# Relative-position attention and MLP block, then a Fourier-filter and MLP block

A Trainium2 kernel in raw Bass, and a series of changes to it. Each change is traced through the code, then its result is given.

The kernel writes one instruction stream per engine and orders the streams only with counting semaphores. Six chunks of 384 tokens are normalised and projected to queries, keys and values, and relative-position operands are built as 32 tiles in four stage sets, then stored to `rel_d`. Twelve heads follow, each with 54 score steps on the tensor engine; row maxima, their transposes and the output transposes pass through a ring of three PSUM banks interleaved with those steps. The sync queue loads the next operands behind counts of `s_ps`, while Pool copies values and splits the MLP weights into a high and a low part. Projection, MLPs, the Fourier transform and its inverse then run chunk by chunk, with the filter between the transforms in five groups.

## The inputs

The reference program's inputs, by name, type and shape:

~~~text
x: float32 [1, 48, 48, 192]
L0_conv_qkv_w: float32 [192, 576]
L0_conv_qkv_b: float32 [576]
L0_conv_proj_w: float32 [192, 192]
L0_conv_proj_b: float32 [192]
L0_conv_rel_pos_h: float32 [95, 16]
L0_conv_rel_pos_w: float32 [95, 16]
L0_conv_ln1_g: float32 [192]
L0_conv_ln1_b: float32 [192]
L0_conv_ln2_g: float32 [192]
L0_conv_ln2_b: float32 [192]
L0_conv_mlp_w1: float32 [192, 768]
L0_conv_mlp_b1: float32 [768]
L0_conv_mlp_w2: float32 [768, 192]
L0_conv_mlp_b2: float32 [192]
L1_conv_g1: float32 [192]
L1_conv_be1: float32 [192]
L1_conv_g2: float32 [192]
L1_conv_be2: float32 [192]
L1_conv_w1: float32 [8, 24, 24, 2]
L1_conv_b1: float32 [8, 24, 2]
L1_conv_w2: float32 [8, 24, 24, 2]
L1_conv_b2: float32 [8, 24, 2]
L1_conv_fc1_w: float32 [192, 768]
L1_conv_fc1_b: float32 [768]
L1_conv_fc2_w: float32 [768, 192]
L1_conv_fc2_b: float32 [192]
~~~

## The kernel

This version passes the check below. Parts that the changes do not touch are left out, as marked.

~~~python
from contextlib import ExitStack
import concourse.bass as bass
from concourse import mybir
F32 = mybir.dt.float32
F16 = mybir.dt.float16
ALU = mybir.AluOpType
ACT = mybir.ActivationFunctionType
AX = mybir.AxisListType.X
ds = bass.ds
S = 48
N = S * S
C = 192
C2 = C // 2
NH = 12
HD = C // NH
SCALE = HD ** -0.5
T = 96
NT = N // T
CT = 4
NC = NT // CT
CW = CT * T
HID = 4 * C
HM = HID // 128
KT = N // 128
QW = 2 * CW
NQ = N // QW
STEPS = NQ * KT
GS = STEPS // NQ
MP = 5
MW = 464
GT = KT // NQ
GU = GT * MP
LEAD = 15
H3 = 3
OR = 6
OT = S // OR
KF = S // 2 + 1
NB = 8
BS = C // NB
R3 = S // 3
NV = 9
QR = 3 * HD + 4 * R3
LAM = 0.01
KG = 5
G = KF // KG
EPS = 1e-5
WS = 256.0
def chunks(body):
    for c in range(NC):
        body(c, c + 1 < NC)
def wait_used(eng, sem, count):
    if not (isinstance(count, int) and count <= 0):
        eng.wait_ge(sem, count)
def norm_chunk(dve, nc, src, stats, mv, rstd, dst, sem, n, dst_free, beside_root=lambda: None):
    dve.nop(nofuse=True)
    for t in range(CT):
# ... lines 57 to 63 left out
    dve.wait_ge(sem["mean"], n + 1)
    nc.vector.tensor_scalar(rstd[:, 0, :], mv[:, :, 1], EPS, None, ALU.add).then_inc(sem["var"], 1)
    beside_root()
    dve.wait_ge(sem["rstd"], n + 1)
# ... lines 68 to 72 left out
def norm_root(pool, nc, rstd, sem, n):
    pool.wait_ge(sem["var"], n + 1)
    nc.gpsimd.tensor_tensor(rstd[:, 1, :], rstd[:, 0, :], rstd[:, 2, :], ALU.pow).then_inc(sem["rstd"], 1)
def build(nc, d, out):
    ctx = ExitStack()
    with ctx:
        def sb(name, shape, dt=F32, where=ctx):
            return where.enter_context(nc.sbuf_tensor(name, shape, dt))
        def sem(name):
            return ctx.enter_context(nc.semaphore(name))
        def norm_sems(name):
            return {k: sem(f"{name}_{k}") for k in ("stats", "mean", "var", "rstd", "out")}
        kq_d = nc.dram_tensor("kq_d", (2, 2, C, N), F16).ap()
        qw_d = nc.dram_tensor("qw_d", (2, C, N), F16).ap()
        rel_d = nc.dram_tensor("rel_d", (2, NH, S, 2, N), F16).ap()
        m_d = nc.dram_tensor("m_d", (2, QW), F16).ap()
        u1_d = nc.dram_tensor("u1_d", (S, 2, KF, C), F32).ap()
        x3_d = nc.dram_tensor("x3_d", (N, C), F32).ap()
        u2_d = nc.dram_tensor("u2_d", (S, 2, KF, C), F32).ap()
# ... lines 92 to 181 left out
        ps = ctx.enter_context(nc.psum_tensor("ps", [128, 8, 512], F32))
# ... lines 183 to 209 left out
        k_out = [sem("k_out0"), sem("k_out1")]
        q_rows_out = [sem("q_rows_out0"), sem("q_rows_out1")]
        qw_ok = sem("qw_ok")
        kqw_out = [sem("kqw_out0"), sem("kqw_out1")]
        qh_in = [sem(f"qh_in{i}") for i in range(NC // 2)]
        qw_in = sem("qw_in")
        op_ps = sem("op_ps")
        op_hi = sem("op_hi")
        op_lo = sem("op_lo")
        q_out = [sem("q_out0"), sem("q_out1")]
        q_first = sem("q_first")
        q_rest = sem("q_rest")
        onehot_k_in = [sem("onehot_k_in0"), sem("onehot_k_in1")]
        onehot_c_in = [sem("onehot_c_in0"), sem("onehot_c_in1")]
        c_in = [sem("c_in0"), sem("c_in1")]
        k_in = [sem("k_in0"), sem("k_in1")]
        qv_in = [sem("qv_in0"), sem("qv_in1")]
        wk_ok = sem("wk_ok")
        rel_pair = sem("rel_pair")
        v_one = sem("v_one")
        at_one = sem("at_one")
        v_in = sem("v_in")
        unit_ps = sem("unit_ps")
        unit_ok = sem("unit_ok")
        mx_red = sem("mx_red")
        m_out = sem("m_out")
        s_ps = sem("s_ps")
        p_ok = sem("p_ok")
# ... lines 238 to 283 left out
        NCONST = [0]
        FIRST = 16 * 5
        def load(eng, dst, src):
            eng.dma_start(dst, src, allow_slow_non_contiguous=True).then_inc(consts, 16)
            NCONST[0] += 16
        def load_weights(eng):
            load(eng, w_proj[C2:C2 + 1, 1, :], d["L0_conv_proj_b"].rearrange("(o c) -> o c", o=1))
            load(eng, w_proj[0:C2, :, :], d["L0_conv_proj_w"].rearrange("(k p) n -> p k n", p=C2))
            for i, bu in enumerate(("L0_conv_mlp_b1", "L1_conv_fc1_b")):
                load(eng, b_up[i][:, :], d[bu].rearrange("(m p) -> p m", p=128))
            load(eng, gain[1][:, :], d["L0_conv_ln2_g"].rearrange("(k p) -> p k", p=C2))
            load(eng, shift[1][:, :], d["L0_conv_ln2_b"].rearrange("(k p) -> p k", p=C2))
            load(eng, gain[2][:, :], d["L1_conv_g2"].rearrange("(k p) -> p k", p=C2))
            load(eng, shift[2][:, :], d["L1_conv_be2"].rearrange("(k p) -> p k", p=C2))
            for i, nm in enumerate(("L0_conv_mlp_b2", "L1_conv_g1", "L1_conv_be1", "L1_conv_fc2_b")):
                load(eng, rows[:, i, :], d[nm].rearrange("(o c) -> o c", o=1).to_broadcast([128, C]))
        def load_transforms(eng):
            load(eng, dft_w[:, :], d["c_dft_w"])
            load(eng, idft_w[:, :], d["c_idft_w"])
            load(eng, dft_h[:, :, :], d["c_dft_h"])
            load(eng, f_b1[:, :, :].rearrange("p r k -> p (r k)"), d["f_b1"].rearrange("r (k p) -> p (r k)", p=C2))
            for r in range(2):
                load(eng, f_b2[r * S:(r + 1) * S, :], d["f_b2"][r:r + 1, :].to_broadcast([S, C]))
        def load_filters(eng, layer):
            eng.wait_ge(fw_zero, 1)
            for b in range(NB):
                p0 = (b % 4) * BS
                load(eng, f_w[p0:p0 + BS, layer, b // 4, :, p0:p0 + BS],
                     d["f_w"][layer, :, b].rearrange("r k o -> k r o"))
        def wait_consts(eng):
            eng.wait_ge(consts, ALL_CONSTS)
        ALL_CONSTS = 16 * (2 + 4 + 2 + 4 + 3 + 1 + 2 + 2 * NB)
        assert GU * 6 == 2 * GS * 5
        GROUP_K = LEAD % 5 + 5
        ROW_STORES = 16 * 4
        def units(first, last):
            at = {x: [] for x in range(2 * STEPS)}
            for x in range(2 * STEPS):
                k = x // 6 * 5 + x % 6 + LEAD
                if x % 6 < 5:
                    if not (last and k // GU >= NQ - 1):
                        at[x].append(("max", k // GU + 1, k % GU))
                elif k % GU == GROUP_K and not (last and k // GU >= NQ):
                    at[x].append(("mt", k // GU, 0))
            for q in range(NQ):
                if not (first and q == 0):
                    at[2 * q * GS + 11].append(("out", q - 1, 0))
            return at
        def chunk_of(x, c):
            return x[:, ds(c, 1), :, :, :].rearrange("p o k l t -> p (o k) l t")
        def is_at(n, head):
            return isinstance(n, int) and n == head
        def units_of(n):
            return units(is_at(n, 0), is_at(n, NH - 1))
        def flat(n):
            return [u for x in range(2 * STEPS) for u in units_of(n)[x]]
        before = [("max", 0, k) for k in range(GU)] + [("max", 1, k) for k in range(LEAD)]
        before.insert(GU + 1, ("mt", 0, 0))
        U_HEAD = len(flat(1))
        U_ALL = len(before) + len(flat(0)) + (NH - 2) * U_HEAD + len(flat(NH - 1)) + 1
        PAIRS = STEPS // 2
        def units_before(n):
            return len(before) + (0 if is_at(n, 0) else n * U_HEAD - 1)
        def units_to(n, kind, group):
            return units_before(n) + [u[:2] for u in flat(n)].index((kind, group)) + 1
        FREE_BANK = 2
        M_STEP = 13
        def ring_slot(n, p, u):
            if is_at(n, NH - 1) and flat(n)[u][:2] == ("out", 1):
                return FREE_BANK
            return (len(before) + (0 if is_at(n, 0) else p * U_HEAD - 1) + u) % RING
        def s4(p, s):
            return (p * STEPS + s) % 4
        RING = 3
        assert U_HEAD % RING == 0 and MW * (MP - 1) < N <= MW * MP <= 512 * MP
        POOL_TILES = 4
        AT_SLOT, PROJECT_SLOT, NORM_SLOT = 64, 72, 92
        OP_ORDER = [(s, i) for tiles in (range(5), range(5, OT)) for s in (0, 2) for i in tiles]
        OP_ORDER += [(s, i) for s in (1, 3) for i in range(OT)]
        STAGE_OF = (0, 2, 1, 3)
        def op_done(s, i):
            return OP_ORDER.index((s, i)) + 1
        def operand_tiles(s, i):
            b = 2 * (OP_ORDER.index((s, i)) % 4)
            if s % 2 == 0:
                o = [x[:, :, i * OR * S:(i + 1) * OR * S].rearrange("p n (b y) -> p b n y", b=2) for x in stage[STAGE_OF[s]]]
                return o, ps[0:2 * S, b:b + 2, 0:9 * S].rearrange("p b (n y) -> p b n y", n=H3)
            o = [x[:, :, :].rearrange("p n (h w) -> p (n h) w", w=S)[:, :, i * OR:(i + 1) * OR]
                 .rearrange("p x (b y) -> p x b y", b=2) for x in stage[STAGE_OF[s]]]
            return o, ps[0:2 * S, b:b + 2, 0:9 * S].rearrange("p b (y x) -> p x b y", y=3)
        @block.sync
        def _(sp):
            def load_x(c):
                wait_used(sp, ln1["out"], c - 1)
                sp.dma_start(xin2[c % 2][:, :, :], x_t[:, c * CT:(c + 1) * CT, :]).then_inc(x_in[c % 2], 16)
# ... lines 379 to 384 left out
            def load_q_rows(c2):
                for c in (2 * c2, 2 * c2 + 1):
                    sp.wait_ge(q_rows_out[c % 2], 32 * (c // 2 + 1))
                load_q96(0, c2)
            def load_q_columns(c2):
                for c in (2 * c2, 2 * c2 + 1):
                    sp.wait_ge(kqw_out[c % 2], 32 * (c // 2 + 1))
                load_q96(1, c2)
            def first(dst, src):
                sp.dma_start(dst, src, allow_slow_non_contiguous=True).then_inc(first_in, 16)
# ... lines 395 to 429 left out
            sp.dma_start(sel[:, :, :], d["c_sel"]).then_inc(sel_in, 16)
            def load_c(n, p, step=None):
                parts = [(qc[p][0:HD, :], kq_d[1, 0:1, ds(n * HD, HD), :]),
                         (kc[p][0:HD, :], kq_d[0, 0:1, ds(n * HD, HD), :])]
                for ab in range(2):
                    parts.append((qc[p][HD + ab * S:HD + (ab + 1) * S, :], rel_d[ab, ds(n, 1), :, 0, :]))
                for i, (dst, src) in enumerate(parts):
                    if step is not None:
                        sp.wait_ge(s_ps, step + i)
                    sp.dma_start(dst, src.rearrange("o p t -> (o p) t")).then_inc(c_in[p], 16)
            def load_k(n, p, step=None):
                for r, part in enumerate((0, 0, 1)):
                    if step is not None:
                        sp.wait_ge(s_ps, step + r)
                    sp.dma_start(ka[r * HD:(r + 1) * HD, p, :],
                                 kq_d[0, part:part + 1, ds(n * HD, HD), :].rearrange("o p t -> (o p) t"))\
                      .then_inc(k_in[p], 16)
            def load_qv(n, q, b, step=None):
                def rows(ab, i):
                    return rel_d[ab, ds(n, 1), i * R3:(i + 1) * R3, :, q * QW:(q + 1) * QW]\
                        .rearrange("o r h t -> (r h) o t").to_broadcast([2 * R3, 3, QW])
                v3 = qv[:, b, :, :].rearrange("p (i j) t -> p i j t", j=3)
                parts = [(qv[r * HD:(r + 1) * HD, b, :, :],
                          kq_d[1, part:part + 1, ds(n * HD, HD), q * QW:(q + 1) * QW]
                          .rearrange("o p t -> p o t").to_broadcast([HD, NV, QW]))
                         for r, part in enumerate((0, 1, 0))]
                for i in range(3):
                    r = 3 * HD
                    parts.append((v3[r:r + 2 * R3, i, :, :], rows(0, i)))
                    r += 2 * R3
                    parts.append((v3[r:r + 2 * R3, :, i, :], rows(1, i)))
                for i, (dst, src) in enumerate(parts):
                    if step is not None:
                        wait_used(sp, s_ps, step + i)
                    sp.dma_start(dst, src).then_inc(qv_in[b], 16)
            def m_through_dram(n, p, q, count):
                b = (p + q) % 2
                sp.wait_ge(unit_ok, count)
                sp.dma_start(m_d[b].rearrange("(k t) -> k t", t=128), mneg[:, :]).then_inc(m_out, 16)
                sp.wait_ge(m_out, 16 * (n * NQ + q + 1))
                sp.dma_start(qv[QR:QR + 1, b, :, :],
                             m_d[b:b + 1, :].unsqueeze(1).to_broadcast([1, NV, QW])).then_inc(qv_in[b], 16)
            def period(n, p):
                last = is_at(n, NH - 1)
                for q in range(1, NQ):
                    step = n * STEPS + (q - 1) * GS
                    load_qv(n, q, (p + q) % 2, step)
                    m_through_dram(n, p, q, units_to(n, "mt", q))
                    if q == 1 and not last:
                        load_k(n + 1, 1 - p, step + M_STEP)
                    if q == 2 and not last and not is_at(n, NH - 2):
                        load_c(n + 2, p, step + M_STEP)
                    if is_at(n, 0):
                        load_mlp(q - 1, step + M_STEP + 3)
                    if is_at(n, 1) and q == 1:
                        load_weights(sp)
                    if is_at(n, 1) and q == 2:
                        load_transforms(sp)
                    if is_at(n, 2):
                        load_filters(sp, q - 1)
                if last:
                    return
                load_qv(n + 1, 0, 1 - p, n * STEPS + (NQ - 1) * GS)
                m_through_dram(n + 1, 1 - p, 0, units_to(n, "mt", NQ))
            def store_rel(s, cols=slice(0, N), i0=0, i1=H3, done=None):
                first_head = 2 * H3 * (s // 2)
                heads = rel_d[s % 2, first_head + 2 * i0:first_head + 2 * i1]
                for hl in range(2):
                    sp.dma_start(heads[:, :, hl, cols].rearrange("(i e) r t -> (e r) i t", e=2),
                                 stage[STAGE_OF[s]][hl][:, i0:i1, cols]).then_inc(done or q_out[s // 2], 16)
            def onehot_c(p):
                sp.dma_start(kc[p][HD:HD + 2 * S, :], d["c_onehot_c"]).then_inc(onehot_c_in[p], 16)
            def onehot_k(p):
                for k in range(2):
                    for h in range(2):
                        r = 3 * HD + 2 * R3 * k + h
                        sp.dma_start(ka[r:r + 2 * R3 - 1:2, p, :], d["c_onehot"][(2 * k + h) * R3:(2 * k + h + 1) * R3, :])\
                          .then_inc(onehot_k_in[p], 16)
                sp.dma_start(ka[QR:QR + 1, p, :], d["c_onehot"][4 * R3:4 * R3 + 1, :]).then_inc(onehot_k_in[p], 16)
            def load_first_c():
                for dst, src in ((qc, kq_d[1]), (kc, kq_d[0])):
                    sp.dma_start(dst[0][0:HD, :], src[0, 0:HD, :]).then_inc(c_in[0], 16)
            onehot_c(0)
            for c in range(2):
                sp.wait_ge(k_out[c], 32 * NC // 2)
            load_first_c()
            sp.wait_ge(op_lo, op_done(0, 3))
            store_rel(0, slice(0, N // 2))
            sp.wait_ge(op_lo, op_done(0, OT - 1))
            sp.dma_start(qc[0][HD:HD + S, :], stage[0][0][0:S, 0, :]).then_inc(c_in[0], 16)
            store_rel(0, slice(N // 2, N))
            sp.wait_ge(op_lo, op_done(1, OT - 1))
            sp.dma_start(qc[0][HD + S:HD + 2 * S, :], stage[2][0][0:S, 0, :]).then_inc(c_in[0], 16)
            store_rel(1, i0=0, i1=1, done=q_first)
            sp.wait_ge(q_out[0], ROW_STORES)
            sp.wait_ge(c_in[0], 64)
            load_k(0, 0)
            onehot_k(0)
            sp.wait_ge(q_first, 32)
            load_qv(0, 0, 0)
            store_rel(1, i0=1, done=q_rest)
            store_rel(2, slice(0, N // 2))
            store_rel(2, slice(N // 2, N))
            sp.wait_ge(op_lo, op_done(3, OT - 1))
            store_rel(3)
            onehot_k(1)
            sp.wait_ge(q_rest, 32)
            sp.wait_ge(q_out[1], ROW_STORES + 32)
            onehot_c(1)
            load_c(1, 1)
            def load_mlp(i, step):
                up, dn = (("L0_conv_mlp_w1", "L0_conv_mlp_w2"), ("L1_conv_fc1_w", "L1_conv_fc2_w"))[i]
                sp.wait_ge(s_ps, step)
                sp.dma_start(w_up_f[i][:, :, :], d[up].rearrange("(k p) n -> p k n", p=C2)).then_inc(w_mlp_in, 16)
                sp.wait_ge(s_ps, step + 2)
                sp.dma_start(w_dn_f[i][:, :, :], d[dn].rearrange("(k p) n -> p k n", p=128)).then_inc(w_mlp_in, 16)
            def two_periods(i):
                period(2 * i, 0)
                period(2 * i + 1, 1)
            for i in range(NH // 2 - 1):
                two_periods(i)
            period(NH - 2, 0)
            period(NH - 1, 1)
            def load_xr(c):
                wait_used(sp, x1_ok, c)
                sp.dma_start(xin[:, :, :], x_t[:, ds(c * CT, CT), :]).then_inc(xr_in, 16)
            u1_t = u1_d.rearrange("(t a) r k c -> (a r k) t c", a=2)
            u2_t = u2_d.rearrange("(t a) r k c -> (a r k) t c", a=2)
            def store_u1(c):
                sp.wait_ge(u_ok, c + 1)
                sp.dma_start(u1_t[:, ds(c * CT, CT), :], u_sb[:, :, :]).then_inc(u_out, 16)
# ... lines 561 to 569 left out
            def f_load(g):
                for r in range(2):
                    sp.dma_start(f_in[r * S:(r + 1) * S, g % 2, :, :],
                                 u1_d[:, r, ds(g * KG, KG), :]).then_inc(f_in_ok[g % 2], 16)
# ... lines 574 to 586 left out
            def load_u2(c):
                wait_used(sp, iw_ps, c)
                sp.dma_start(u_sb[:, :, :], u2_t[:, ds(c * CT, CT), :]).then_inc(u2_in, 16)
# ... lines 590 to 613 left out
        def _(pool):
            nc.gpsimd.memset(rstd[:, 2, :], -0.5).then_inc(exponent, 1)
            pool.wait_ge(exponent, 1)
            for i in range(2):
# ... lines 618 to 620 left out
            pool.wait_ge(ones_row, 1)
            nc.gpsimd.memset(f_w[:, :, :, :, :], 0.0).then_inc(fw_zero, 1)
            def columns_first(c):
                wait_used(pool, kqw_out[c % 2], 32 * (c // 2))
                for i in range(2):
                    pool.wait_ge(kq_lo, 4 * c + 3 + i)
                    nc.gpsimd.tensor_copy(khlw[:, c % 2, i, :, :].rearrange("p l (w h) -> p l w h", w=S),
                                          khl[:, c % 2, 2 + i, :, :].rearrange("p l (h w) -> p l w h", w=S))\
                      .then_inc(qw_ok, 1)
# ... lines 630 to 632 left out
            pool.wait_ge(ln1["rstd"], 2)
            nc.gpsimd.memset(mask[4 * HD:6 * HD, 2:3], -1.0).then_inc(halves, 1)
            pool.wait_ge(halves, 1)
            nc.gpsimd.tensor_copy(half_of[:, 1:2], mask[:, 0:1])
            nc.gpsimd.tensor_scalar(half_of[:, 0:1], mask[:, 0:1], -1.0, 1.0, ALU.mult, ALU.add).then_inc(halves, 1)
            for c in range(NC):
                if c + 2 < NC:
                    norm_root(pool, nc, rstd, ln1, c + 2)
                columns_first(c)
            pool.wait_ge(op_ps, 4 * OT)
            pool.wait_ge(q_first, 32)
            pool.wait_ge(q_rest, 32)
            nc.gpsimd.memset(v_ext[:, :, :, HD:HD + 1], 1.0)
            nc.gpsimd.memset(v_ext[:, :, :, HD + 1:32], 0.0).then_inc(v_one, 1)
            pool.wait_ge(v_one, 1)
            pool.wait_ge(v_ok, 3 * NC)
            def copy_v(n, p):
                nc.gpsimd.tensor_copy(v_ext[:, p, :, 0:HD],
                                      v_all[:, ds(n, 1), :, :].rearrange("p o j c -> p (o j) c")).then_inc(v_in, 1)
            copy_v(0, 0)
            copy_v(1, 1)
            pool.wait_ge(q_out[1], ROW_STORES + 32)
            pool.wait_ge(v_in, 2)
            nc.gpsimd.memset(at_t[C2:C2 + 1, 1, :], 1.0).then_inc(at_one, 1)
            pool.wait_ge(at_one, 1)
            pool.wait_ge(w_mlp_in, 64)
            for w in w_up_f + w_dn_f:
                nc.gpsimd.tensor_scalar(w[:, :, :], w[:, :, :], WS, None, ALU.mult).then_inc(w_scaled, 1)
            pool.wait_ge(w_scaled, 4)
            for i in range(2):
                for f, hi in ((w_up_f[i], w_up[i][:, :, 0, :]), (w_dn_f[i], w_dn[i][:, 0, :, :])):
                    nc.gpsimd.tensor_copy(hi, f[:, :, :]).then_inc(w_hi, 1)
            pool.wait_ge(w_hi, 4)
            for i in range(2):
                for f, hi, lo in ((w_up_f[i], w_up[i][:, :, 0, :], w_up[i][:, :, 1, :]),
                                  (w_dn_f[i], w_dn[i][:, 0, :, :], w_dn[i][:, 1, :, :])):
                    nc.gpsimd.tensor_tensor(lo, f[:, :, :], hi, ALU.subtract).then_inc(w_pair, 1)
            for i in range(1, NH // 2):
                for p in range(2):
                    pool.wait_ge(pv_ps, (2 * i + p - 1) * PAIRS)
                    copy_v(2 * i + p, p)
            wait_consts(pool)
            def lo_of_hidden(c, sems, tiles=range(HM)):
                for m in tiles:
                    pool.wait_ge(sems["hi"], c * HM + m + 1)
                    nc.gpsimd.tensor_tensor(hid[:, m, 1, :], hid_f[:, m, :], hid[:, m, 0, :],
                                            ALU.subtract).then_inc(sems["lo"], 1)
            def bias_into(c, row, norm, done):
                pool.wait_ge(norm["out"], c + 1)
                x1_c = x1[:, ds(c * CT, CT), :]
                nc.gpsimd.tensor_tensor(x1_c, x1_c, rows[0:T, row:row + 1, :].to_broadcast([T, CT, C]),
                                        ALU.add).then_inc(done, 1)
            def block0(c, more):
                lo_of_hidden(c, up0, range(POOL_TILES))
# ... lines 687 to 692 left out
            def skip(c):
                pool.wait_ge(h1_ok, c + 1)
                nc.gpsimd.tensor_tensor(r3[:, ds(c * CT, CT), :], h1[:, :, :], y_sb[:, :, :],
                                        ALU.add).then_inc(r3_ok, 1)
            norm_root(pool, nc, rstd, ln2, 0)
# ... lines 698 to 700 left out
            def bias_into_wide(c):
                pool.wait_ge(x3t_in[c % 2], 16 * (c // 2 + 1))
                x = x3t[:, c % 2, :, :]
                nc.gpsimd.tensor_tensor(x, x, rows[:, 3:4, :].to_broadcast([128, 3, C]), ALU.add).then_inc(x3b_ok, 1)
            def block1(c, more):
                if more:
                    norm_root(pool, nc, rstd, ln4, c + 1)
                pool.wait_ge(up1["lo"], (c + 1) * HM)
                bias_into_wide(c)
            norm_root(pool, nc, rstd, ln4, 0)
            chunks(block1)
        @block.scalar
        def _(act):
# ... lines 714 to 719 left out
            def in_key_order(x):
                return x.rearrange("p (j a b) -> p a j b", j=3, b=R3)
# ... lines 722 to 732 left out
            def table_hi(i):
                act.wait_ge(rel_in[i], 16)
                nc.scalar.activation(rel_hi[i][:, :, :], rel[i][:, :, :], ACT.Copy).then_inc(rel_h16, 1)
# ... lines 736 to 758 left out
            act.wait_ge(unit_ok, before.index(("mt", 0, 0)) + 1)
            act.dma_start(m_d[0].rearrange("(k t) -> k t", t=128), mneg[:, :]).then_inc(m_out, 16)
            act.wait_ge(m_out, 16)
            act.dma_start(qv[QR:QR + 1, 0, :, :],
                          m_d[0:1, :].unsqueeze(1).to_broadcast([1, NV, QW])).then_inc(qv_in[0], 16)
            act.wait_ge(q_first, 32)
            act.wait_ge(q_rest, 32)
            def attn_transposed(c, bank=4):
                act.wait_ge(at_ps, c + 1)
                wait_used(act, pr_ps, c)
                nc.scalar.activation(at_t[0:C2, :, :], ps[0:C2, bank:bank + 2, 0:CW], ACT.Copy).then_inc(att_ok, 1)
            def norm_transposed(c, i, ps_sem, done, bank=4):
                act.wait_ge(ps_sem, c + 1)
                wait_used(act, x_lo, c + i * NC)
                for k in range(2):
                    nc.scalar.activation(xnt_f[:, k, :], ps[0:C2, bank + k, 0:CW], ACT.Identity,
                                         bias=shift[1 + i][:, k:k + 1], scale=gain[1 + i][:, k:k + 1])\
                      .then_inc(done, 1)
                act.wait_ge(done, 2 * c + 2)
                nc.scalar.activation(chunk_of(xnt_all, c)[:, :, 0, :], xnt_f[:, :, :], ACT.Copy).then_inc(x_hi, 1)
            def period(n, p):
# ... lines 780 to 815 left out
            def gelus(c, i, sems, between):
                wait_used(act, sems["lo"], c * HM)
                def hi(m):
                    act.wait_ge(sems["act"], c * HM + m + 1)
                    nc.scalar.activation(hid[:, m, 0, :], hid_f[:, m, :], ACT.Copy).then_inc(sems["hi"], 1)
                for m in range(HM):
                    if m == 2:
                        between()
                    act.wait_ge(sems["up_ps"], c * HM + m + 1)
                    nc.scalar.activation(hid_f[:, m, :], ps[:, m % 2, 0:CW], ACT.Gelu,
                                         bias=b_up[i][:, m:m + 1], scale=1 / WS).then_inc(sems["act"], 1)
                    if m == 1:
                        wait_used(act, sems["dn_ps"], c)
# ... lines 829 to 878 left out
        def _(pe):
            def mm(o, l, r, start=True, stop=True):
                return nc.tensor.matmul(o, l, r, start=start, stop=stop)
# ... lines 882 to 886 left out
            def stay_awake(count, bank, x):
                for _ in range(count):
                    mm(ps[:, bank, 0:CW], x[:, 0:128], x[:, 0:CW])
# ... lines 890 to 924 left out
            def op_tile(s, i):
                g, tile = s // 2, OP_ORDER.index((s, i))
                if tile >= 4:
                    pe.wait_ge(op_lo, tile - 3)
                for j in range(OR):
                    r, bank = OR * i + j, ps[0:2 * S, 2 * (tile % 4) + j // 3, 0:9 * S]
# ... lines 931 to 938 left out
            for s, i in OP_ORDER:
# ... lines 940 to 943 left out
                op_tile(s, i)
            pe.wait_ge(op_lo, 4 * OT)
            pe.wait_ge(onehot_c_in[0], 16)
            def ring_unit(n, p, unit, count, slot):
                kind, group, k = unit
                other = group // NQ % 2 if group > 0 else 0
                hp, q = (p + other) % 2, group % NQ
                if kind == "max" and is_at(n, 0) and group == NQ and k == 0:
                    pe.wait_ge(onehot_c_in[1], 16)
                if kind == "max" and q == 0 and k == 0:
                    pe.wait_ge(c_in[hp], 64 * ((n // 2) + 1 + (p if other else 0)))
                if not (isinstance(count, int) and count < RING):
                    ends = is_at(n, NH - 1) and kind == "out" and group > 0
                    pe.wait_ge(unit_ok, count - (0 if ends else RING - 1))
                if kind == "max":
                    qt, w = q * GT + k // MP, k % MP * MW
                    end = min(w + MW, N)
                    mm_quarters(slot, end - w, qc[hp][0:HD + 2 * S, qt * 128:(qt + 1) * 128],
                                kc[hp][0:HD + 2 * S, w:end]).then_inc(unit_ps, 1)
                elif kind == "mt":
                    pe.wait_ge(mx_red, n * NQ + group + 1)
                    nc.tensor.matmul(ps[0:GT, slot, 0:128], mx[:, q * GT:(q + 1) * GT], ident[:, :],
                                     start=True, stop=True, tile_position=(0, 0)).then_inc(unit_ps, 1)
                else:
                    pe.wait_ge(o_ok, n * NQ + group + 1)
                    for t in range(CT):
                        for c in range(0, T, 32):
                            ins = nc.tensor.matmul(ps[c:c + 32, slot, t * 2 * (HD + 1):(t + 1) * 2 * (HD + 1)],
                                                   o_sb[:, (NQ * p + group) % 2, t * T + c:t * T + c + 32],
                                                   sel[:, :, :].rearrange("p h c -> p (h c)"), start=True,
                                                   stop=True, tile_position=(0, c))
                    ins.then_inc(unit_ps, 1)
            def attn_transposed(c, bank=4):
                if c > 1:
                    pe.wait_ge(unit_ok, U_ALL)
                wait_used(pe, xn2_ok, 2 * c)
                transposes(attn[:, c * CT:(c + 1) * CT, :], bank).then_inc(at_ps, 1)
            def project(c, bank=6):
                pe.wait_ge(att_ok, c + 1)
                for t in range(CT):
                    for k in range(2):
                        ins = mm(ps[0:T, bank + t // 2, (t % 2) * C:(t % 2 + 1) * C],
                                 at_t[0:C2 + k, k, t * T:(t + 1) * T], w_proj[0:C2 + k, k, :],
                                 start=(k == 0), stop=(k == 1))
                ins.then_inc(pr_ps, 1)
            def norm_transposed(c, norm, done, bank=4):
                pe.wait_ge(norm["out"], c + 1)
                transposes(xh2[0], bank).then_inc(done, 1)
            for u, unit in enumerate(before):
                ring_unit(0, 0, unit, u, u % RING)
            pe.wait_ge(v_one, 1)
            pe.wait_ge(onehot_k_in[0], 80)
            pe.wait_ge(sel_in, 16)
            def scores(n, p, s, j):
                k0, q = (s % GS) * 128, s // GS
                if j == 0 and (s >= 2 or not is_at(n, 0)):
                    pe.wait_ge(p_ok, n * STEPS + s - 1)
                v = (2 - s % GS // 6) * 3 + 2 - s % 3
                if s % GS == 0 and j == 0:
                    pe.wait_ge(qv_in[(p + q) % 2], 160 * (3 * (n // 2) + (3 * p + q) // 2 + 1))
                ins = mm_quarters(3 + 2 * (s % 2) + j, CW, ka[0:QR + 1, p, k0:k0 + 128],
                                  qv[0:QR + 1, (p + q) % 2, v, j * CW:(j + 1) * CW])
                if j == 1:
                    ins.then_inc(s_ps, 1)
            def values(n, p, s):
                q = s // GS
                pe.wait_ge(p_ok, n * STEPS + s + 2)
                if s % GS == 0 and not (is_at(n, 0) and q == 0):
                    pe.wait_ge(o_ok, n * NQ + q)
                for e in range(2):
                    for j in range(2):
# ... lines 1015 to 1020 left out
            def period(n, p):
                at, u = units_of(n), 0
                if is_at(n, 1):
                    pe.wait_ge(onehot_k_in[1], 80)
                pe.wait_ge(k_in[p], 48 * ((n // 2) + 1))
                def slot_units(x):
                    nonlocal u
                    if is_at(n, NH - 1):
                        if x == AT_SLOT:
                            pe.wait_ge(unit_ok, units_before(n) + u)
                            attn_transposed(0, 0)
                        if x == PROJECT_SLOT:
                            pe.wait_ge(at_one, 1)
                            project(0, 0)
                        if x == NORM_SLOT:
                            pe.wait_ge(x1_ok, 1)
                            norm_transposed(0, ln2, t2_ps, 0)
                    for unit in at[x]:
                        ring_unit(n, p, unit, units_before(n) + u, ring_slot(n, p, u))
                        u += 1
                for s in range(0, STEPS, 2):
                    scores(n, p, s, 0)
                    scores(n, p, s, 1)
                    slot_units(2 * s)
                    scores(n, p, s + 1, 0)
                    slot_units(2 * s + 1)
                    scores(n, p, s + 1, 1)
                    slot_units(2 * s + 2)
                    if s == 0 and not is_at(n, 0):
                        values(n - 1, 1 - p, STEPS - 2)
                    if s == 0:
                        pe.wait_ge(v_in, n + 1)
                    else:
                        values(n, p, s - 2)
# ... lines 1055 to 1088 left out
            def down(c, i, sems, half_way):
# ... lines 1090 to 1100 left out
                def down_tile(t):
                    return ps[0:W, 2 + t // 2, (t % 2) * C:(t % 2 + 1) * C]
                wait_used(pe, sems["sum"], c)
                for tiles in (range(HM - 2), range(HM - 2, HM - 1), range(HM - 1, HM)):
                    pe.wait_ge(sems["hi"], c * HM + tiles.stop)
                    for t in (0, 2):
                        hi_products(t, tiles)
                if i == 1:
                    half_way()
                pe.wait_ge(sems["lo"], (c + 1) * HM)
                for t in (0, 2):
                    lo_products(t)
# ... lines 1113 to 1124 left out
            def block0(c, more):
# ... lines 1126 to 1134 left out
                if c > 0:
# ... lines 1136 to 1139 left out
                    dft(c - 1)
            pe.wait_ge(w_pair, 4)
            chunks(block0)
            pe.wait_ge(u_ok, NC - 1)
# ... lines 1144 to 1214 left out
        def _(dve):
            def norm1(c):
                dve.wait_ge(x_in[c % 2], 16 * (c // 2 + 1))
                norm_chunk(dve, nc, xin2[c % 2], stats, mv, rstd, xh2[c % 2], ln1, c,
                           lambda: wait_used(dve, t1_ps, c - 1))
            norm1(0)
            norm1(1)
            def table_parts(i):
                dve.wait_ge(rel_h16, i + 1)
                dve.wait_ge(halves, 1)
                nc.vector.scalar_tensor_tensor(out=rel_hi[i][:, :, :], in0=rel_hi[i][:, :, :],
                                               scalar=mask[:, 2:3], in1=rel[i][:, :, :],
                                               op0=ALU.mult, op1=ALU.add).then_inc(rel_pair, 1)
            for c in range(NC):
                if c + 2 < NC:
                    norm1(c + 2)
                if c in (1, 3):
                    table_parts(c // 2)
                for i in range(4):
                    dve.wait_ge(kq_hi, 4 * c + i + 1)
                    lo, hi, x = khl[:, c % 2, i, 1, :], khl[:, c % 2, i, 0, :], ps[0:C2, 2 + i, 0:CW]
                    nc.vector.tensor_tensor(lo, x, hi, ALU.subtract).then_inc(kq_lo, 1)
                dve.wait_ge(v_ps, c + 1)
                for j in range(3):
                    nc.vector.tensor_copy(v_all[:, :, ds(c * 3 + j, 1), :].rearrange("p n o c -> p n (o c)"),
                                          ps[:, 6 + j // 2, (j % 2) * C:(j % 2 + 1) * C]
                                          .rearrange("p (n c) -> p n c", c=HD)).then_inc(v_ok, 1)
            dve.wait_ge(stat_done, 4)
            for tile, (s, i) in enumerate(OP_ORDER):
                dve.wait_ge(op_hi, tile + 1)
                (out_hi, out_lo), x = operand_tiles(s, i)
                nc.vector.tensor_tensor(out_lo, x, out_hi, ALU.subtract).then_inc(op_lo, 1)
            for c in range(2):
                dve.wait_ge(k_out[c], 32 * NC // 2)
                dve.wait_ge(q_rows_out[c], 32 * NC // 2)
            def lo_of_input(c, i):
                dve.wait_ge(x_hi, i * NC + c + 1)
                x = chunk_of(xnt_all, c)
                nc.vector.tensor_tensor(x[:, :, 1, :], xnt_f[:, :, :], x[:, :, 0, :], ALU.subtract).then_inc(x_lo, 1)
            def projected(c, bank=6, beside_root=lambda: None):
                dve.wait_ge(pr_ps, c + 1)
                dve.wait_ge(xr_in, 16 * (c + 1))
# ... lines 1257 to 1263 left out
            def ring_unit(n, p, unit, count, slot):
                kind, group, k = unit
                q = group % NQ
                dve.wait_ge(unit_ps, count + 1)
                if kind == "max":
                    if k == 0:
                        wait_used(dve, mx_red, 0 if is_at(n, 0) and group < NQ else n * NQ + group - 2)
                    nc.vector.tensor_reduce(mx_p[:, q * GT + k // MP, k % MP:k % MP + 1], ps[:, slot, 0:min(MW, N - k % MP * MW)], AX,
                                            ALU.max).then_inc(unit_ok, 1)
                    if k == GU - 1:
                        dve.wait_ge(unit_ok, count + 1)
                        nc.vector.tensor_reduce(mx[:, q * GT:(q + 1) * GT], mx_p[:, q * GT:(q + 1) * GT, :], AX,
                                                ALU.max).then_inc(mx_red, 1)
                elif kind == "mt":
                    if not (is_at(n, 0) and group == 0):
                        dve.wait_ge(m_out, 16 * (n * NQ + group))
                    nc.vector.tensor_scalar(mneg[:, :], ps[0:GT, slot, 0:128], -1.0, None,
                                            ALU.mult).then_inc(unit_ok, 1)
                else:
                    o = ps[0:T, slot, 0:2 * CT * (HD + 1)].rearrange("p (t h c) -> p h t c", h=2, c=HD + 1)
                    r = rden[:, :].rearrange("p (h t) -> p h t", h=2)
                    head = n - 1 if group < 0 else n
                    dve.wait_ge(unit_ok, count)
                    nc.vector.reciprocal(r, o[:, :, :, HD]).then_inc(den_ok, 1)
                    dve.wait_ge(den_ok, n * NQ + group + 1)
                    a = attn[:, 2 * CT * q:2 * CT * (q + 1), ds(head * HD, HD)]
                    nc.vector.tensor_tensor(a.rearrange("p (h t) c -> p h t c", h=2), o[:, :, :, 0:HD],
                                            r.unsqueeze(3).to_broadcast([T, 2, CT, HD]),
                                            ALU.mult).then_inc(unit_ok, 1)
            def period(n, p):
                for u, unit in enumerate(flat(n)):
# ... lines 1295 to 1309 left out
            def mlp_sum(c, sems, res_ok, free):
# ... lines 1311 to 1313 left out
                nc.vector.scalar_tensor_tensor(out=y_sb[:, :, :].rearrange("p (a b) c -> p a (b c)", a=2),
                                               in0=ps[0:T, 2:4, 0:2 * C], scalar=1 / WS,
                                               in1=x1[:, ds(c * CT, CT), :].rearrange("p (a b) c -> p a (b c)", a=2),
                                               op0=ALU.mult, op1=ALU.add).then_inc(sems["sum"], 1)
            def lo_of_hidden(c, sems, tiles):
                for m in tiles:
                    dve.wait_ge(sems["hi"], c * HM + m + 1)
                    nc.vector.tensor_tensor(hid[:, m, 1, :], hid_f[:, m, :], hid[:, m, 0, :],
                                            ALU.subtract).then_inc(sems["lo"], 1)
            def block0(c, more):
                tiles = range(POOL_TILES, HM)
# ... lines 1325 to 1335 left out
                nc.vector.tensor_tensor(h1[:, :, :], xh2[1][:, :, :],
                                        rows[0:T, 1:2, :].to_broadcast([T, CT, C]), ALU.mult).then_inc(h1_mul, 1)
                dve.wait_ge(h1_mul, c + 1)
                nc.vector.tensor_tensor(h1[:, :, :], h1[:, :, :],
                                        rows[0:T, 2:3, :].to_broadcast([T, CT, C]), ALU.add).then_inc(h1_ok, 1)
            chunks(block0)
            for g in range(G):
# ... lines 1343 to 1354 left out
                wait_used(dve, fi_ps, g)
                nc.vector.tensor_tensor(f_o[:, :, :], f_y[:, :, :], f_c[:, :, :], ALU.subtract).then_inc(fo_ok, 1)
            dve.wait_ge(r3_ok, NC)
            def inverse(c, beside_root):
# ... lines 1359 to 1388 left out
_FLAT = ("L0_conv_qkv_w", "L0_conv_proj_w", "L0_conv_proj_b", "L0_conv_ln1_g", "L0_conv_ln1_b", "L0_conv_ln2_g",
# ... lines 1390 to 1436 left out
def kernel(**inputs):
# ... lines 1438 to 1454 left out
    d = {k: nc.dram_tensor(f"in_{k}", a.shape, mybir.dt.from_np(a.dtype), kind="ExternalInput").ap()
         for k, a in arrays.items()}
    out = nc.dram_tensor("out_0", (N, C), F32, kind="ExternalOutput").ap()
# ... lines 1458 to 1461 left out
~~~

## The check

Each version is built for the chip and then run in the instruction-level simulator with its race detector on. The run must end, and the outputs must be finite and agree with the reference within bounds. A version can fail by a data race (a PSUM bank conflict among them), a semaphore race, a deadlock, NaN or inf, wrong values, a read of memory that it has not written, or a refusal by the build. The simulator fills memory that was never written with NaN and refuses most reads of bytes that still belong to an earlier tile.

## Change 1, to the kernel above

~~~diff
--- before.py
+++ after.py
@@ -992,6 +992,7 @@
             for u, unit in enumerate(before):
                 ring_unit(0, 0, unit, u, u % RING)
             pe.wait_ge(v_one, 1)
+            pe.wait_ge(at_one, 1)
             pe.wait_ge(onehot_k_in[0], 80)
             pe.wait_ge(sel_in, 16)
             def scores(n, p, s, j):
@@ -1030,7 +1031,6 @@
                             pe.wait_ge(unit_ok, units_before(n) + u)
                             attn_transposed(0, 0)
                         if x == PROJECT_SLOT:
-                            pe.wait_ge(at_one, 1)
                             project(0, 0)
                         if x == NORM_SLOT:
                             pe.wait_ge(x1_ok, 1)
~~~

The change moves the tensor engine's wait on `at_one` from just before `project(0, 0)` in the last head to just before the first head's scores. Two things are to be checked: whether the Pool queue can reach the `at_one` increment without any tensor-engine instruction that follows the new wait, and whether the ones written to `at_t` are still ordered before `project` reads them.

On the Pool queue the memset that increments `at_one` stands behind waits on `op_ps`, `q_first`, `q_rest`, `v_one`, `v_ok`, `q_out[1]` and `v_in`. `q_out[1]` needs `ROW_STORES + 32` = 96: two `store_rel(2, ...)` calls and `store_rel(3)`, each with two DMAs of 16. From `load_first_c()` to those stores the sync queue waits on `op_lo`, `q_out[0]`, `c_in[0]` and `q_first`; `load_k(0, 0)` and `load_qv(0, 0, 0)` pass no `step`, so they skip `s_ps`. The tensor engine itself passes `pe.wait_ge(op_lo, 4 * OT)`, 32, before the new wait, and the 18 `v_ok` copies precede those tiles on the Vector queue. `v_in` reaches 2 through Pool's own `copy_v` calls. Whatever stands earlier on Pool is already behind `pe.wait_ge(v_one, 1)`, the line above the new wait. No score is needed.

`project` reads `at_t[0:C2 + k, k, ...]`, so k = 1 includes row 96, which the memset of `at_t[C2:C2 + 1, 1, :]` writes. `attn_transposed` on Scalar writes rows 0 to 95 only. `at_one` becomes 1 when the memset completes, and the tensor queue must pass its wait ahead of head 0 before it reaches `project(0, 0)` in head 11. The ones are in place.

Verdict: it passes the check.

Result: the version passed the check.

## Change 2, to the kernel above

This one passes the check and is taken as given; a later change starts from it.

~~~diff
--- before.py
+++ after.py
@@ -219,6 +219,7 @@
         q_out = [sem("q_out0"), sem("q_out1")]
         q_first = sem("q_first")
         q_rest = sem("q_rest")
+        q_cols = sem("q_cols")
         onehot_k_in = [sem("onehot_k_in0"), sem("onehot_k_in1")]
         onehot_c_in = [sem("onehot_c_in0"), sem("onehot_c_in1")]
         c_in = [sem("c_in0"), sem("c_in1")]
@@ -316,6 +317,7 @@
         assert GU * 6 == 2 * GS * 5
         GROUP_K = LEAD % 5 + 5
         ROW_STORES = 16 * 4
+        LATE_STORES = 16 * 2 * H3
         def units(first, last):
             at = {x: [] for x in range(2 * STEPS)}
             for x in range(2 * STEPS):
@@ -480,17 +482,22 @@
                     if q == 2 and not last and not is_at(n, NH - 2):
                         load_c(n + 2, p, step + M_STEP)
                     if is_at(n, 0):
+                        store_rel(3, i0=q - 1, i1=q, done=q_cols)
+                    if is_at(n, 1):
                         load_mlp(q - 1, step + M_STEP + 3)
-                    if is_at(n, 1) and q == 1:
+                    if is_at(n, 2) and q == 1:
                         load_weights(sp)
-                    if is_at(n, 1) and q == 2:
+                    if is_at(n, 2) and q == 2:
                         load_transforms(sp)
-                    if is_at(n, 2):
+                    if is_at(n, 3):
                         load_filters(sp, q - 1)
                 if last:
                     return
                 load_qv(n + 1, 0, 1 - p, n * STEPS + (NQ - 1) * GS)
                 m_through_dram(n + 1, 1 - p, 0, units_to(n, "mt", NQ))
+                if is_at(n, 0):
+                    store_rel(3, i0=NQ - 1, done=q_cols)
+                    sp.wait_ge(q_cols, LATE_STORES)
             def store_rel(s, cols=slice(0, N), i0=0, i1=H3, done=None):
                 first_head = 2 * H3 * (s // 2)
                 heads = rel_d[s % 2, first_head + 2 * i0:first_head + 2 * i1]
@@ -528,15 +535,15 @@
             sp.wait_ge(q_first, 32)
             load_qv(0, 0, 0)
             store_rel(1, i0=1, done=q_rest)
+            sp.wait_ge(op_lo, op_done(3, OT - 1))
+            sp.wait_ge(m_out, 16)
             store_rel(2, slice(0, N // 2))
             store_rel(2, slice(N // 2, N))
-            sp.wait_ge(op_lo, op_done(3, OT - 1))
-            store_rel(3)
-            onehot_k(1)
             sp.wait_ge(q_rest, 32)
-            sp.wait_ge(q_out[1], ROW_STORES + 32)
+            sp.wait_ge(q_out[1], ROW_STORES)
             onehot_c(1)
             load_c(1, 1)
+            onehot_k(1)
             def load_mlp(i, step):
                 up, dn = (("L0_conv_mlp_w1", "L0_conv_mlp_w2"), ("L1_conv_fc1_w", "L1_conv_fc2_w"))[i]
                 sp.wait_ge(s_ps, step)
@@ -651,26 +658,31 @@
                                       v_all[:, ds(n, 1), :, :].rearrange("p o j c -> p (o j) c")).then_inc(v_in, 1)
             copy_v(0, 0)
             copy_v(1, 1)
-            pool.wait_ge(q_out[1], ROW_STORES + 32)
+            pool.wait_ge(q_cols, LATE_STORES)
             pool.wait_ge(v_in, 2)
             nc.gpsimd.memset(at_t[C2:C2 + 1, 1, :], 1.0).then_inc(at_one, 1)
             pool.wait_ge(at_one, 1)
-            pool.wait_ge(w_mlp_in, 64)
-            for w in w_up_f + w_dn_f:
-                nc.gpsimd.tensor_scalar(w[:, :, :], w[:, :, :], WS, None, ALU.mult).then_inc(w_scaled, 1)
-            pool.wait_ge(w_scaled, 4)
-            for i in range(2):
-                for f, hi in ((w_up_f[i], w_up[i][:, :, 0, :]), (w_dn_f[i], w_dn[i][:, 0, :, :])):
-                    nc.gpsimd.tensor_copy(hi, f[:, :, :]).then_inc(w_hi, 1)
-            pool.wait_ge(w_hi, 4)
-            for i in range(2):
-                for f, hi, lo in ((w_up_f[i], w_up[i][:, :, 0, :], w_up[i][:, :, 1, :]),
-                                  (w_dn_f[i], w_dn[i][:, 0, :, :], w_dn[i][:, 1, :, :])):
-                    nc.gpsimd.tensor_tensor(lo, f[:, :, :], hi, ALU.subtract).then_inc(w_pair, 1)
+            def split_weights():
+                pool.wait_ge(v_in, 4)
+                pool.wait_ge(w_mlp_in, 64)
+                for w in w_up_f + w_dn_f:
+                    nc.gpsimd.tensor_scalar(w[:, :, :], w[:, :, :], WS, None, ALU.mult).then_inc(w_scaled, 1)
+                pool.wait_ge(w_scaled, 4)
+                for i in range(2):
+                    for f, hi in ((w_up_f[i], w_up[i][:, :, 0, :]), (w_dn_f[i], w_dn[i][:, 0, :, :])):
+                        nc.gpsimd.tensor_copy(hi, f[:, :, :]).then_inc(w_hi, 1)
+                pool.wait_ge(w_hi, 4)
+                for i in range(2):
+                    for f, hi, lo in ((w_up_f[i], w_up[i][:, :, 0, :], w_up[i][:, :, 1, :]),
+                                      (w_dn_f[i], w_dn[i][:, 0, :, :], w_dn[i][:, 1, :, :])):
+                        nc.gpsimd.tensor_tensor(lo, f[:, :, :], hi, ALU.subtract).then_inc(w_pair, 1)
+                pool.wait_ge(w_pair, 4)
             for i in range(1, NH // 2):
                 for p in range(2):
                     pool.wait_ge(pv_ps, (2 * i + p - 1) * PAIRS)
                     copy_v(2 * i + p, p)
+                if i == 1:
+                    split_weights()
             wait_consts(pool)
             def lo_of_hidden(c, sems, tiles=range(HM)):
                 for m in tiles:
~~~

## Change 3, to the kernel above

~~~diff
--- before.py
+++ after.py
@@ -645,6 +645,8 @@
             nc.gpsimd.memset(v_ext[:, :, :, HD:HD + 1], 1.0)
             nc.gpsimd.memset(v_ext[:, :, :, HD + 1:32], 0.0).then_inc(v_one, 1)
             pool.wait_ge(v_one, 1)
+            nc.gpsimd.memset(at_t[C2:C2 + 1, 1, :], 1.0).then_inc(at_one, 1)
+            pool.wait_ge(at_one, 1)
             pool.wait_ge(v_ok, 3 * NC)
             def copy_v(n, p):
                 nc.gpsimd.tensor_copy(v_ext[:, p, :, 0:HD],
~~~

The change adds an earlier memset of the ones row of `at_t`, with its own `at_one` increment and wait, and keeps the later memset. Two things are to be checked: whether the bytes of `at_t[C2:C2 + 1, 1, :]` hold nothing that a `store_rel` has still to read at that point, and whether `at_one` at 1 still orders both memsets before `project`.

`store_rel` reads `stage[STAGE_OF[s]][hl][:, i0:i1, cols]` in the layout `"(e r) i t"` with e = 2 and r = 48, so it reads rows 0 to 95. `C2` is 96, and the early memset writes row 96 alone. No `store_rel` reads that row, so the first place holds.

The early memset brings `at_one` to 1 and Pool waits for it there. The kept memset later raises it to 2, but the line behind it is still `pool.wait_ge(at_one, 1)`, already met. `pool.wait_ge(w_mlp_in, 64)` counts only weight loads. The multiplies therefore issue with the second memset unconfirmed. Those over `w_up_f` cover 96 rows; the first over `w_dn_f` covers 128, row 96 included.

The Trainium skill's GPSIMD Engine Reference says consecutive Pool instructions are no barrier between Q7 cores. In the simulator a one-row memset that starts at row 96 and a 128-row multiply that starts at row 0 are not split over the cores alike, so two cores can write partitions 96 to 111 with no wait between. `project(0, 0)` has the same stale count, but only in head 11. This is a data race.

Verdict: it fails with a data race.

Result: the version failed with a data race.

~~~text
RaceCondition: Serialization hazard (Pool instruction with Q7 core 0 writing SBUF partitions 96-111 then Pool instruction with Q7 core 6 writing SBUF partitions 96-111): the earlier instruction is Pool instruction #38 and engine Pool is only synchronized with Pool instructions through #37 when the current instruction issues; two Q7 cores both reading, or both writing, the same 16 SBUF partitions at the same time can corrupt data and hang the Pool engine (seen on trn2 hardware). Make the Pool engine wait for the earlier instruction's completion before it issues the current one.
Earlier instruction:
I-1335 :  PL Memset wait:S[v_in]>=2 out=[dt.float32@at_t_set+74112:[[768, 1], [1, 384]]] mode=Const constant=1065353216  update:S[at_one]++1
Current instruction:
[cut]
~~~

## Change 4, on top of change 2

~~~diff
--- before.py
+++ after.py
@@ -1042,7 +1042,6 @@
                             pe.wait_ge(unit_ok, units_before(n) + u)
                             attn_transposed(0, 0)
                         if x == PROJECT_SLOT:
-                            pe.wait_ge(at_one, 1)
                             project(0, 0)
                         if x == NORM_SLOT:
                             pe.wait_ge(x1_ok, 1)
@@ -1240,8 +1239,8 @@
             for c in range(NC):
                 if c + 2 < NC:
                     norm1(c + 2)
-                if c in (1, 3):
-                    table_parts(c // 2)
+                if c in (1, 2):
+                    table_parts(c - 1)
                 for i in range(4):
                     dve.wait_ge(kq_hi, 4 * c + i + 1)
                     lo, hi, x = khl[:, c % 2, i, 1, :], khl[:, c % 2, i, 0, :], ps[0:C2, 2 + i, 0:CW]
@@ -1253,6 +1252,8 @@
                                           .rearrange("p (n c) -> p n c", c=HD)).then_inc(v_ok, 1)
             dve.wait_ge(stat_done, 4)
             for tile, (s, i) in enumerate(OP_ORDER):
+                if s == 3 and i == 0:
+                    dve.wait_ge(q_out[1], ROW_STORES)
                 dve.wait_ge(op_hi, tile + 1)
                 (out_hi, out_lo), x = operand_tiles(s, i)
                 nc.vector.tensor_tensor(out_lo, x, out_hi, ALU.subtract).then_inc(op_lo, 1)
~~~

The change drops the `at_one` wait before `project(0, 0)`, runs `table_parts(1)` one chunk earlier, and adds a Vector wait on `q_out[1]` before the first `s = 3` tile. Two things are to be checked: whether the `store_rel(2)` calls can be issued without `op_lo` from any `s = 3` tile, and whether another wait orders the `at_t` memset before `project` reads that row.

`OP_ORDER` holds 32 tiles: 16 for `s` 0 and 2, then 8 for `s = 1`, then 8 for `s = 3`. With the new line the Vector queue stops before its 25th tile, with `op_lo` at 24, until `q_out[1]` reaches `ROW_STORES` = 64. In the version it starts from, that count comes from the two `store_rel(2, ...)` calls, four DMAs of 16, since `store_rel(3, ...)` increments `q_cols`. Ahead of both calls the sync queue has `sp.wait_ge(op_lo, op_done(3, OT - 1))`, which is 32.

For the other place, Pool passes `pool.wait_ge(at_one, 1)` before it issues `copy_v(2, 0)`, which raises `v_in` to 3. The tensor engine needs `v_in` at 3 in head 2, well before `project(0, 0)` in head 11. The dropped wait is covered.

So the circle closes at the first place. Vector waits for 64 on `q_out[1]`, which stays 0; the stores wait for `op_lo` at 32; the missing 8 increments are Vector's own `s = 3` tiles. The tensor engine stalls too, since its tile 28 waits for `op_lo` at 25. Nothing can move: a deadlock.

Verdict: it deadlocks.

Result: the version deadlocked.

~~~text
DeadlockException: Deadlock detected!
simulate(): machine quiescent with 44 timeline(s) still parked — deadlock:
  core 0 I-1330: parked on SemWait { wait: SyncWait { sync_type: semaphore, id: 144, ant_name: Some("op_ps"), wait_mode: sem_ge_imm, wait_value: Some(32), wait_reg: None }, receive_overhead_ns: 8 }
  core 0 I-1680: parked on SemWait { wait: SyncWait { sync_type: semaphore, id: 144, ant_name: Some("op_ps"), wait_mode: sem_ge_imm, wait_value: Some(29), wait_reg: None }, receive_overhead_ns: 8 }
  core 0 I-1682: parked on DeviceAcquire { device: Engine { engine: Activation, component: WAIT_STAGE }, role: OTHER, parts: DeviceParts { mask: 65535, mode: 0 } }
  core 0 I-1684: parked on DeviceAcquire { device: Engine { engine: Activation, component: WAIT_STAGE }, role: OTHER, parts: DeviceParts { mask: 65535, mode: 0 } }
[cut]
~~~
